# A change to a kernel

A Trainium2 kernel in raw Bass. Each change is traced through the code before it is run; then its result is given, and at the end why.

## The kernel

This version passes the check below.

~~~python
from contextlib import ExitStack
import concourse.bass as bass
from concourse import mybir
P = 128
Q = 32
F32 = mybir.dt.float32
I32 = mybir.dt.int32
ACT = mybir.ActivationFunctionType
ALU = mybir.AluOpType
def dlrm_tower(nc, dense, ids, tables, w_top1, b_top1, w_top2, b_top2, w_top3, out):
    B, D = dense.shape
    F = len(tables)
    NF = F + 1
    H1, H2 = w_top1.shape[1], w_top2.shape[1]
    U = 4
    BLOCKS = B // (U * P)
    BS = U * P
    NG = 4
    NCOL = 28
    CH = NCOL // 4
    TG = 4
    TGROUPS = -(-NF // TG)
    UG = 8
    UNITS = P // (NG * UG)
    N1, N2 = H1 // P, H2 // P
    assert D == P and F < NCOL <= Q and B == BLOCKS * BS
    with ExitStack() as ctx:
        def sb(name, shape, dt=F32):
            return ctx.enter_context(nc.sbuf_tensor(name, shape, dt))
        def psum(name, shape):
            return ctx.enter_context(nc.psum_tensor(name, shape, F32))
        def sem(name):
            return ctx.enter_context(nc.semaphore(name))
        ident = sb("ident", [P, P])
        ids_sb = sb("ids_sb", [P, U, F], I32)
        rows = sb("rows", [P, U, NF, D])
        xt = sb("xt", [P, 2, P, Q])
        dense_t = sb("dense_t", [P, BS])
        feat = sb("feat", [P, CH, BS])
        w1_pairs = sb("w1_pairs", [P, CH, H1])
        w1_dense = sb("w1_dense", [P, 2, H1])
        w1_x = sb("w1_x", [P, H1])
        w2 = sb("w2", [P, N1, H2])
        w3 = sb("w3", [P, N2])
        b1 = sb("b1", [P, N1])
        b2 = sb("b2", [P, N2])
        h1 = sb("h1", [P, N1, BS])
        h2 = sb("h2", [P, N2, BS])
        y = sb("y", [1, B])
        ps_t = [psum(f"ps_t{i}", [P, TG * P]) for i in range(2)]
        ps_g = [psum(f"ps_g{i}", [P, UG, P]) for i in range(2)]
        ps_m = [psum(f"ps_m{i}", [P, BS]) for i in range(2)]
        ident_zero, ident_ready = sem("ident_zero"), sem("ident_ready")
        pads_ready = sem("pads_ready")
        w1_zero, w1_loaded, w1_summed = sem("w1_zero"), sem("w1_loaded"), sem("w1_summed")
        wx_loaded, wr_loaded = sem("wx_loaded"), sem("wr_loaded")
        ids_loaded = [sem(f"ids_loaded{u}") for u in range(U)]
        dense_loaded = [sem(f"dense_loaded{u}") for u in range(U)]
        gathered = [sem(f"gathered{u}") for u in range(U)]
        tiles_begun = sem("tiles_begun")
        slot_free = sem("slot_free")
        t_ready = [sem(f"t_ready{i}") for i in range(2)]
        t_free = [sem(f"t_free{i}") for i in range(2)]
        g_ready = sem("g_ready")
        g_free = [sem(f"g_free{i}") for i in range(2)]
        m_ready = [sem(f"m_ready{i}") for i in range(2)]
        m_free = [sem(f"m_free{i}") for i in range(2)]
        y_stored = sem("y_stored")
        block = ctx.enter_context(nc.Block())
        def pair_row(a, b):
            return D + F + a * (F - 1) - a * (a - 1) // 2 + b - a - 1
        @block.gpsimd
        def _(pool):
            pool.wait_ge(ident_zero, 1)
            nc.gpsimd.affine_select(out=ident[:, :], in_=ident[:, :], compare_op=ALU.not_equal, fill=1.0,
                                    base=0, pattern=[[-1, P]], channel_multiplier=1).then_inc(ident_ready, 1)
            with pool.Fori(0, BLOCKS) as s:
                for u in range(U):
                    pool.wait_ge(ids_loaded[u], 16 * (s + 1))
                    pool.wait_ge(slot_free, U * s + u + 1)
                    pool.sem_inc(tiles_begun, 1)
                    for f in range(F):
                        pool.indirect_dma_start(
                            rows[:, u, f, :], None, tables[f],
                            bass.IndirectOffsetOnAxis(ids_sb[:, u, f:f + 1], 0)).then_inc(gathered[u], 16)
        @block.sync
        def _(sp):
            with sp.Fori(0, BLOCKS) as s:
                for u in range(U):
                    sp.wait_ge(slot_free, U * s + u + 1)
                    sp.dma_start(ids_sb[:, u, :], ids[bass.ds(s * BS + u * P, P), :]).then_inc(ids_loaded[u], 16)
                    sp.dma_start(rows[:, u, F, :], dense[bass.ds(s * BS + u * P, P), :])\
                        .then_inc(dense_loaded[u], 16)
            sp.wait_ge(y_stored, 16 * BLOCKS)
        def move_transposed(eng, copy, parity, s, u):
            for k in range(TGROUPS):
                m = TGROUPS * u + k
                if m % 2 != parity:
                    continue
                n = min(TG, NF - TG * k)
                eng.wait_ge(t_ready[parity], TGROUPS * U // 2 * s + m // 2 + 1)
                src = ps_t[parity][:, 0:n * P].rearrange("p (f b) -> p b f", f=n)
                if k == TGROUPS - 1:
                    copy(dense_t[:, u * P:(u + 1) * P], ps_t[parity][:, (n - 1) * P:n * P])
                copy(xt[:, u % 2, :, TG * k:TG * k + n], src).then_inc(t_free[parity], 1)
        def move_gram(eng, copy, mine, quads, s, u):
            for v in range(UNITS):
                eng.wait_ge(g_ready, UNITS * (U * s + u) + v + 1)
                for q in quads:
                    for j in range(4):
                        src = ps_g[v % 2][Q * q:Q * q + Q, :, q * NCOL:(q + 1) * NCOL]\
                            .rearrange("p i (c j) -> p j i c", j=4)[:, j]
                        b = u * P + v * NG * UG + q
                        dst = feat[Q * j:Q * j + Q, :, b:b + NG * (UG - 1) + 1:NG].rearrange("p c i -> p i c")
                        last = copy(dst, src)
                last.then_inc(g_free[mine], 1)
        @block.vector
        def _(dve):
            nc.vector.memset(ident[:, :], 0.0).then_inc(ident_zero, 1)
            dve.sem_inc(slot_free, U)
            dve.sem_inc(t_free[0], 1)
            dve.sem_inc(g_free[0], 2)
            dve.sem_inc(m_free[1], 1)
            nc.vector.memset(xt[:, :, :, NF:Q], 0.0).then_inc(pads_ready, 1)
            nc.vector.memset(w1_pairs[:, :, :], 0.0).then_inc(w1_zero, 1)
            dve.wait_ge(wx_loaded, 32)
            nc.vector.tensor_tensor(w1_x[:, :], w1_dense[:, 0, :], w1_dense[:, 1, :], ALU.add)\
                .then_inc(w1_summed, 1)
            dve.wait_ge(wr_loaded, 16 * (N1 + N2 + N2 + 1))
            with dve.Fori(0, BLOCKS) as s:
                for u in range(U):
                    move_transposed(dve, nc.vector.tensor_copy, 0, s, u)
                    move_gram(dve, nc.vector.tensor_copy, 0, (0, 1), s, u)
                for k, (dst, bias) in enumerate([(h1[:, 1], b1[:, 1:2]), (h1[:, 3], b1[:, 3:4]),
                                                 (h2[:, 1], b2[:, 1:2])]):
                    dve.wait_ge(m_ready[1], 3 * s + k + 1)
                    nc.vector.tensor_scalar(dst, ps_m[1][:, :], bias, 0.0, ALU.add, ALU.max)\
                        .then_inc(m_free[1], 1)
        @block.scalar
        def _(act):
            act.sem_inc(t_free[1], 1)
            act.sem_inc(g_free[1], 2)
            act.sem_inc(m_free[0], 1)
            act.dma_start(w1_dense[:, 0, :], w_top1[0:D, :]).then_inc(wx_loaded, 16)
            act.dma_start(w1_dense[:, 1, :], w_top1[w_top1.shape[0] - D:, :]).then_inc(wx_loaded, 16)
            act.wait_ge(w1_zero, 1)
            for a in range(F - 1):
                c, j = a // 4, a % 4
                act.dma_start(w1_pairs[Q * j + a + 1:Q * j + F, c, :],
                              w_top1[pair_row(a, a + 1):pair_row(a, F - 1) + 1, :]).then_inc(w1_loaded, 16)
            for j in range(4):
                n = len(range(j, F, 4))
                act.dma_start(w1_pairs[Q * j + F:Q * j + F + 1, 0:n, :],
                              w_top1[D + j:D + F:4, :].unsqueeze(0)).then_inc(w1_loaded, 16)
            act.dma_start(w2[:, :, :], w_top2.rearrange("(k p) n -> p k n", p=P)).then_inc(wr_loaded, 16)
            for k in range(N2):
                act.dma_start(w3[:, k:k + 1], w_top3[k * P:(k + 1) * P, :]).then_inc(wr_loaded, 16)
            for k in range(N1):
                act.dma_start(b1[:, k:k + 1], b_top1[k * P:(k + 1) * P].unsqueeze(1)).then_inc(wr_loaded, 16)
            for k in range(N2):
                act.dma_start(b2[:, k:k + 1], b_top2[k * P:(k + 1) * P].unsqueeze(1)).then_inc(wr_loaded, 16)
            act.wait_ge(wr_loaded, 16 * (N1 + N2 + N2 + 1))
            with act.Fori(0, BLOCKS) as s:
                for u in range(U):
                    move_transposed(act, nc.scalar.copy, 1, s, u)
                    move_gram(act, nc.scalar.copy, 1, (2, 3), s, u)
                for k, (dst, bias) in enumerate([(h1[:, 0], b1[:, 0:1]), (h1[:, 2], b1[:, 2:3]),
                                                 (h2[:, 0], b2[:, 0:1])]):
                    act.wait_ge(m_ready[0], 4 * s + k + 1)
                    nc.scalar.activation(dst, ps_m[0][:, :], ACT.Relu, bias=bias).then_inc(m_free[0], 1)
                act.wait_ge(m_ready[0], 4 * s + 4)
                nc.scalar.copy(y[:, bass.ds(s * BS, BS)], ps_m[0][0:1, :]).then_inc(m_free[0], 1)
                act.wait_ge(m_free[0], 4 * s + 5)
                act.dma_start(out[bass.ds(s * BS, BS), :].rearrange("b o -> o b"),
                              y[:, bass.ds(s * BS, BS)]).then_inc(y_stored, 16)
        @block.tensor
        def _(pe):
            pe.wait_ge(ident_ready, 1)
            pe.wait_ge(pads_ready, 1)
            with pe.Fori(0, BLOCKS) as s:
                for u in range(U):
                    pe.wait_ge(dense_loaded[u], 16 * (s + 1))
                    pe.wait_ge(gathered[u], 16 * F * (s + 1))
                    for k in range(TGROUPS):
                        m = TGROUPS * u + k
                        pe.wait_ge(t_free[m % 2], TGROUPS * U // 2 * s + m // 2 + 1)
                        for i in range(min(TG, NF - TG * k)):
                            last = nc.tensor.transpose(ps_t[m % 2][:, i * P:(i + 1) * P],
                                                       rows[:, u, TG * k + i, :], ident[:, :])
                        last.then_inc(t_ready[m % 2], 1)
                    for i in range(2):
                        pe.wait_ge(t_free[i], TGROUPS * U // 2 * s + (TGROUPS * (u + 1) + 1 - i) // 2 + 1)
                    for v in range(UNITS):
                        for i in range(2):
                            pe.wait_ge(g_free[i], UNITS * U * s + UNITS * u + v + 1)
                        for i in range(UG):
                            b = (v * UG + i) * NG
                            last = nc.tensor.matmul(
                                ps_g[v % 2][:, i, 0:NG * NCOL],
                                xt[:, u % 2, b:b + NG, :],
                                xt[:, u % 2, b:b + NG, 0:NCOL], start=True, stop=True)
                            if v == 0 and i == 0:
                                last.then_inc(slot_free, 1)
                        last.then_inc(g_ready, 1)
                pe.wait_ge(w1_summed, 1)
                pe.wait_ge(w1_loaded, 16 * (F - 1 + 4))
                pe.wait_ge(wr_loaded, 16 * (N1 + N2 + N2 + 1))
                for i in range(2):
                    pe.wait_ge(g_free[i], UNITS * U * (s + 1) + 2)
                for n in range(N1):
                    per = 4 if n % 2 == 0 else 3
                    pe.wait_ge(m_free[n % 2], per * s + n // 2 + 1)
                    nc.tensor.matmul(ps_m[n % 2][:, :], w1_x[:, n * P:(n + 1) * P], dense_t[:, :],
                                     start=True, stop=False)
                    for c in range(CH):
                        last = nc.tensor.matmul(ps_m[n % 2][:, :], w1_pairs[:, c, n * P:(n + 1) * P],
                                                feat[:, c, :], start=False, stop=(c == CH - 1))
                    last.then_inc(m_ready[n % 2], 1)
                for i in range(2):
                    pe.wait_ge(m_free[i], (4 - i) * s + 3)
                for n in range(N2):
                    for k in range(N1):
                        last = nc.tensor.matmul(ps_m[n][:, :], w2[:, k, n * P:(n + 1) * P], h1[:, k, :],
                                                start=(k == 0), stop=(k == N1 - 1))
                    last.then_inc(m_ready[n], 1)
                for i in range(2):
                    pe.wait_ge(m_free[i], (4 - i) * s + 4)
                for k in range(N2):
                    last = nc.tensor.matmul(ps_m[0][0:1, :], w3[:, k:k + 1], h2[:, k, :],
                                            start=(k == 0), stop=(k == N2 - 1))
                last.then_inc(m_ready[0], 1)
_TABLES = 26
_INS = (["r_dense_features", "ids"] + [f"tbl_{f}" for f in range(_TABLES)]
        + ["W_top1", "b_top1", "W_top2", "b_top2", "W_top3"])
def kernel(**inputs):
    import numpy as np
    import concourse.bacc as bacc
    from concourse.bass_utils import run_bass_kernel_spmd
    nc = bacc.Bacc("TRN2", target_bir_lowering=False, num_devices=1)
    arrays, ap = {}, {}
    for name in _INS:
        a = np.ascontiguousarray(inputs[name])
        arrays[f"in_{name}"] = a
        ap[name] = nc.dram_tensor(f"in_{name}", a.shape, mybir.dt.from_np(a.dtype), kind="ExternalInput").ap()
    out = nc.dram_tensor("out_y", (inputs["ids"].shape[0], 1), F32, kind="ExternalOutput").ap()
    dlrm_tower(nc, ap["r_dense_features"], ap["ids"], [ap[f"tbl_{f}"] for f in range(_TABLES)],
               ap["W_top1"], ap["b_top1"], ap["W_top2"], ap["b_top2"], ap["W_top3"], out)
    r = run_bass_kernel_spmd(nc, [arrays], core_ids=[0])
    return r.results[0]["out_y"]
~~~

## The check

Each version is built for the chip and then run in the instruction-level simulator with its race detector on. The run must end, and the outputs must be finite and agree with the reference within bounds. A version can fail by a data race, a semaphore race, a deadlock, NaN or inf, wrong values, a read of memory that it has not written, or a refusal by the build. The simulator fills memory that was never written with NaN and refuses most reads of bytes that still belong to an earlier tile. The race detector takes semaphore waits and drains, with what follows from them, as order. Queue order serves between TensorE's matmuls and transposes, except in the row-tile case below; on another engine it does not order a compute instruction's write after an earlier compute instruction's read, whatever the distance. It also counts as data races, when nothing orders them, two engines on one PSUM bank and 32-partition quadrant, reads included; two matmuls from different row tiles of one tiling mode into one bank and quadrant; and two Pool instructions in which different Q7 cores both read or both write the same 16 partitions, the cores being counted from each operand's start partition. A wait on an engine's compute instruction covers its earlier compute instructions. Most reads of SBUF or PSUM bytes last written under another tensor's name are refused, padding included.

## Change 1, to the kernel above

~~~diff
--- before.py
+++ after.py
@@ -4,26 +4,47 @@
 P = 128
 Q = 32
 F32 = mybir.dt.float32
+F32R = mybir.dt.float32r
 I32 = mybir.dt.int32
 ACT = mybir.ActivationFunctionType
 ALU = mybir.AluOpType
-def dlrm_tower(nc, dense, ids, tables, w_top1, b_top1, w_top2, b_top2, w_top3, out):
+PICKED = (2, 3, 17, 18, 19, 21)
+def runs(fields):
+    out = []
+    for at, f in enumerate(fields):
+        if out and out[-1][1] + out[-1][2] == f:
+            out[-1][2] += 1
+        else:
+            out.append([at, f, 1])
+    return out
+def dlrm_tower(nc, dense, ids, ids_t, tables, w_top1, b_top1, w_top2, b_top2, w_top3, out):
     B, D = dense.shape
     F = len(tables)
     NF = F + 1
     H1, H2 = w_top1.shape[1], w_top2.shape[1]
     U = 4
-    BLOCKS = B // (U * P)
     BS = U * P
+    BLOCKS = B // BS
     NG = 4
     NCOL = 28
     CH = NCOL // 4
-    TG = 4
-    TGROUPS = -(-NF // TG)
     UG = 8
     UNITS = P // (NG * UG)
     N1, N2 = H1 // P, H2 // P
-    assert D == P and F < NCOL <= Q and B == BLOCKS * BS
+    turned = [f for f in range(NF) if f not in PICKED]
+    TG = 4
+    TGROUPS = -(-len(turned) // TG)
+    NT = TGROUPS * U // 2
+    NP = len(PICKED)
+    V = tables[PICKED[0]].shape[0]
+    VC = 8
+    VP = V // VC
+    RING = 4
+    lots = [list(range(-(-NP * u // U), -(-NP * (u + 1) // U))) for u in range(U)]
+    OH = [len(range(i, NP, 2)) for i in range(2)]
+    PER = [OH[0] + 4, OH[1] + 3]
+    assert all(tables[f].shape[0] == V for f in PICKED) and V == VC * VP and VP <= P and VC % RING == 0
+    assert D == P and F < NCOL <= Q and B == BLOCKS * BS and TGROUPS * U % 2 == 0 and BLOCKS > 1
     with ExitStack() as ctx:
         def sb(name, shape, dt=F32):
             return ctx.enter_context(nc.sbuf_tensor(name, shape, dt))
@@ -32,9 +53,17 @@
         def sem(name):
             return ctx.enter_context(nc.semaphore(name))
         ident = sb("ident", [P, P])
-        ids_sb = sb("ids_sb", [P, U, F], I32)
-        rows = sb("rows", [P, U, NF, D])
-        xt = sb("xt", [P, 2, P, Q])
+        ids_sb = sb("ids_sb", [P, B // P, F], I32)
+        ids_now = sb("ids_now", [P, U, F], I32)
+        rows = sb("rows", [P, U, len(turned), D])
+        xt = sb("xt", [P, P, Q])
+        looked = sb("looked", [P, 2, NP, BS])
+        raw = sb("raw", [VP, 2, VC, D])
+        tbl_hi = sb("tbl_hi", [VP, 2, VC, D], F32R)
+        tbl_lo = sb("tbl_lo", [VP, 2, VC, D], F32R)
+        ids_row = sb("ids_row", [P, 2, BS], I32)
+        onehot = sb("onehot", [VP, RING, BS], F32R)
+        row_no = sb("row_no", [P, VC])
         dense_t = sb("dense_t", [P, BS])
         feat = sb("feat", [P, CH, BS])
         w1_pairs = sb("w1_pairs", [P, CH, H1])
@@ -51,14 +80,21 @@
         ps_g = [psum(f"ps_g{i}", [P, UG, P]) for i in range(2)]
         ps_m = [psum(f"ps_m{i}", [P, BS]) for i in range(2)]
         ident_zero, ident_ready = sem("ident_zero"), sem("ident_ready")
+        row_no_ready = sem("row_no_ready")
         pads_ready = sem("pads_ready")
         w1_zero, w1_loaded, w1_summed = sem("w1_zero"), sem("w1_loaded"), sem("w1_summed")
         wx_loaded, wr_loaded = sem("wx_loaded"), sem("wr_loaded")
-        ids_loaded = [sem(f"ids_loaded{u}") for u in range(U)]
+        ids_loaded, ids_copied = sem("ids_loaded"), sem("ids_copied")
+        tiles_begun = sem("tiles_begun")
         dense_loaded = [sem(f"dense_loaded{u}") for u in range(U)]
         gathered = [sem(f"gathered{u}") for u in range(U)]
-        tiles_begun = sem("tiles_begun")
         slot_free = sem("slot_free")
+        raw_loaded = [sem(f"raw_loaded{i}") for i in range(2)]
+        hi_ready, lo_ready = sem("hi_ready"), sem("lo_ready")
+        ids_ready = sem("ids_ready")
+        onehot_ready = sem("onehot_ready")
+        onehot_begun = sem("onehot_begun")
+        filled = sem("filled")
         t_ready = [sem(f"t_ready{i}") for i in range(2)]
         t_free = [sem(f"t_free{i}") for i in range(2)]
         g_ready = sem("g_ready")
@@ -69,40 +105,62 @@
         block = ctx.enter_context(nc.Block())
         def pair_row(a, b):
             return D + F + a * (F - 1) - a * (a - 1) // 2 + b - a - 1
+        def m_base(i, s):
+            return PER[i] * s + OH[i]
+        def before(k):
+            return 2 if k >= 2 else k + NP - max(x for x in range(NP) if x % 2 == k % 2)
         @block.gpsimd
         def _(pool):
             pool.wait_ge(ident_zero, 1)
             nc.gpsimd.affine_select(out=ident[:, :], in_=ident[:, :], compare_op=ALU.not_equal, fill=1.0,
                                     base=0, pattern=[[-1, P]], channel_multiplier=1).then_inc(ident_ready, 1)
+            nc.gpsimd.iota(row_no[:, :], pattern=[[1, VC]], base=0, channel_multiplier=VC,
+                           allow_small_or_imprecise_dtypes=True).then_inc(row_no_ready, 1)
+            pool.wait_ge(ids_loaded, 16)
             with pool.Fori(0, BLOCKS) as s:
                 for u in range(U):
-                    pool.wait_ge(ids_loaded[u], 16 * (s + 1))
                     pool.wait_ge(slot_free, U * s + u + 1)
+                    nc.gpsimd.tensor_copy(ids_now[:, u, :], ids_sb[:, U * s + u, :]).then_inc(ids_copied, 1)
+                    pool.wait_ge(ids_copied, U * s + u + 1)
                     pool.sem_inc(tiles_begun, 1)
-                    for f in range(F):
+                    for at, f in enumerate(turned[:-1]):
                         pool.indirect_dma_start(
-                            rows[:, u, f, :], None, tables[f],
-                            bass.IndirectOffsetOnAxis(ids_sb[:, u, f:f + 1], 0)).then_inc(gathered[u], 16)
+                            rows[:, u, at, :], None, tables[f],
+                            bass.IndirectOffsetOnAxis(ids_now[:, u, f:f + 1], 0)).then_inc(gathered[u], 16)
         @block.sync
         def _(sp):
-            with sp.Fori(0, BLOCKS) as s:
-                for u in range(U):
-                    sp.wait_ge(slot_free, U * s + u + 1)
-                    sp.dma_start(ids_sb[:, u, :], ids[bass.ds(s * BS + u * P, P), :]).then_inc(ids_loaded[u], 16)
-                    sp.dma_start(rows[:, u, F, :], dense[bass.ds(s * BS + u * P, P), :])\
-                        .then_inc(dense_loaded[u], 16)
+            def load_lookup(blk, k, first=False):
+                b, f = k % 2, PICKED[k]
+                if not (first and k < 2):
+                    sp.wait_ge(onehot_ready, VC * (NP * blk + k - before(k) + 1))
+                src = tables[f].rearrange("(p c) d -> p c d", c=VC)
+                most = VP // 16 * 16
+                sp.dma_start(raw[0:most, b], src[0:most]).then_inc(raw_loaded[b], 16)
+                sp.dma_start(raw[most:VP, b], src[most:VP]).then_inc(raw_loaded[b], 16)
+                sp.dma_start(ids_row[:, b, :], ids_t[f:f + 1, bass.ds(blk * BS, BS)].broadcast_to([P, BS]))\
+                    .then_inc(raw_loaded[b], 16)
+            sp.dma_start(ids_sb[:, :, :], ids.rearrange("(t p) f -> p t f", p=P)).then_inc(ids_loaded, 16)
+            for k in range(NP):
+                load_lookup(0, k, first=True)
+            with sp.Fori(0, BLOCKS - 1) as s:
+                for k in range(NP):
+                    load_lookup(s + 1, k)
             sp.wait_ge(y_stored, 16 * BLOCKS)
         def move_transposed(eng, copy, parity, s, u):
             for k in range(TGROUPS):
                 m = TGROUPS * u + k
                 if m % 2 != parity:
                     continue
-                n = min(TG, NF - TG * k)
-                eng.wait_ge(t_ready[parity], TGROUPS * U // 2 * s + m // 2 + 1)
-                src = ps_t[parity][:, 0:n * P].rearrange("p (f b) -> p b f", f=n)
-                if k == TGROUPS - 1:
-                    copy(dense_t[:, u * P:(u + 1) * P], ps_t[parity][:, (n - 1) * P:n * P])
-                copy(xt[:, u % 2, :, TG * k:TG * k + n], src).then_inc(t_free[parity], 1)
+                group = turned[TG * k:TG * k + TG]
+                bank = ps_t[parity]
+                eng.wait_ge(t_ready[parity], NT * s + m // 2 + 1)
+                if F in group:
+                    at = group.index(F)
+                    copy(dense_t[:, u * P:(u + 1) * P], bank[:, at * P:(at + 1) * P])
+                for at, f, n in runs(group):
+                    last = copy(xt[:, :, f:f + n],
+                                bank[:, at * P:(at + n) * P].rearrange("p (f b) -> p b f", f=n))
+                last.then_inc(t_free[parity], 1)
         def move_gram(eng, copy, mine, quads, s, u):
             for v in range(UNITS):
                 eng.wait_ge(g_ready, UNITS * (U * s + u) + v + 1)
@@ -114,33 +172,100 @@
                         dst = feat[Q * j:Q * j + Q, :, b:b + NG * (UG - 1) + 1:NG].rearrange("p c i -> p i c")
                         last = copy(dst, src)
                 last.then_inc(g_free[mine], 1)
+        def move_looked(eng, copy, i, blk, base, ks):
+            for k in ks:
+                if k % 2 == i:
+                    eng.wait_ge(m_ready[i], base + k // 2 + 1)
+                    copy(looked[:, blk % 2, k, :], ps_m[i][:, :]).then_inc(m_free[i], 1)
         @block.vector
         def _(dve):
+            def make_onehots(blk, base, ks):
+                for k in ks:
+                    r, b = NP * blk + k, k % 2
+                    dve.wait_ge(hi_ready, r + 1)
+                    nc.vector.tensor_tensor(tbl_lo[:, b], raw[:, b], tbl_hi[:, b].bitcast(F32), ALU.subtract)\
+                        .then_inc(lo_ready, 1)
+                    dve.wait_ge(ids_ready, r + 1)
+                    for c in range(VC):
+                        dve.wait_ge(onehot_begun, VC * r + c + 1)
+                        nc.vector.tensor_scalar(onehot[:, c % RING, :], ps_t[b][0:VP, :], row_no[0:VP, c:c + 1],
+                                                None, ALU.is_equal).then_inc(onehot_ready, 1)
+                move_looked(dve, nc.vector.tensor_copy, 1, blk, base, ks)
+            def block_steps(s, look):
+                for u in range(U):
+                    move_transposed(dve, nc.vector.tensor_copy, 0, s, u)
+                    if look:
+                        make_onehots(s + 1, m_base(1, s), lots[u])
+                    move_gram(dve, nc.vector.tensor_copy, 0, (0, 1), s, u)
+                at = m_base(1, s) + (OH[1] if look else 0)
+                for k, (dst, bias) in enumerate([(h1[:, 1], b1[:, 1:2]), (h1[:, 3], b1[:, 3:4]),
+                                                 (h2[:, 1], b2[:, 1:2])]):
+                    dve.wait_ge(m_ready[1], at + k + 1)
+                    nc.vector.tensor_scalar(dst, ps_m[1][:, :], bias, 0.0, ALU.add, ALU.max)\
+                        .then_inc(m_free[1], 1)
             nc.vector.memset(ident[:, :], 0.0).then_inc(ident_zero, 1)
             dve.sem_inc(slot_free, U)
             dve.sem_inc(t_free[0], 1)
             dve.sem_inc(g_free[0], 2)
             dve.sem_inc(m_free[1], 1)
-            nc.vector.memset(xt[:, :, :, NF:Q], 0.0).then_inc(pads_ready, 1)
+            dve.sem_inc(onehot_begun, RING - 1)
+            nc.vector.memset(xt[:, :, NF:Q], 0.0).then_inc(pads_ready, 1)
             nc.vector.memset(w1_pairs[:, :, :], 0.0).then_inc(w1_zero, 1)
+            dve.wait_ge(row_no_ready, 1)
+            for k in range(0, NP, 2):
+                make_onehots(0, 0, range(k, min(k + 2, NP)))
             dve.wait_ge(wx_loaded, 32)
             nc.vector.tensor_tensor(w1_x[:, :], w1_dense[:, 0, :], w1_dense[:, 1, :], ALU.add)\
                 .then_inc(w1_summed, 1)
             dve.wait_ge(wr_loaded, 16 * (N1 + N2 + N2 + 1))
-            with dve.Fori(0, BLOCKS) as s:
-                for u in range(U):
-                    move_transposed(dve, nc.vector.tensor_copy, 0, s, u)
-                    move_gram(dve, nc.vector.tensor_copy, 0, (0, 1), s, u)
-                for k, (dst, bias) in enumerate([(h1[:, 1], b1[:, 1:2]), (h1[:, 3], b1[:, 3:4]),
-                                                 (h2[:, 1], b2[:, 1:2])]):
-                    dve.wait_ge(m_ready[1], 3 * s + k + 1)
-                    nc.vector.tensor_scalar(dst, ps_m[1][:, :], bias, 0.0, ALU.add, ALU.max)\
-                        .then_inc(m_free[1], 1)
+            with dve.Fori(0, BLOCKS - 1) as s:
+                block_steps(s, True)
+            block_steps(BLOCKS - 1, False)
         @block.scalar
         def _(act):
+            def block_steps(s, look):
+                for u in range(U):
+                    move_transposed(act, nc.scalar.copy, 1, s, u)
+                    for i in range(2):
+                        act.wait_ge(m_free[i], m_base(i, s) + 1)
+                    for at, f, n in runs(PICKED):
+                        last = nc.scalar.copy(xt[:, :, f:f + n],
+                                              looked[:, s % 2, at:at + n, u * P:(u + 1) * P]
+                                              .rearrange("p f b -> p b f"))
+                    last.then_inc(filled, 1)
+                    if look:
+                        split_tables(s, u)
+                    move_gram(act, nc.scalar.copy, 1, (2, 3), s, u)
+                    if look:
+                        act.dma_start(rows[:, u, len(turned) - 1, :],
+                                      dense[bass.ds((s + 1) * BS + u * P, P), :]).then_inc(dense_loaded[u], 16)
+                at = m_base(0, s) + (OH[0] if look else 0)
+                for k, (dst, bias) in enumerate([(h1[:, 0], b1[:, 0:1]), (h1[:, 2], b1[:, 2:3]),
+                                                 (h2[:, 0], b2[:, 0:1])]):
+                    act.wait_ge(m_ready[0], at + k + 1)
+                    nc.scalar.activation(dst, ps_m[0][:, :], ACT.Relu, bias=bias).then_inc(m_free[0], 1)
+                act.wait_ge(m_ready[0], at + 4)
+                nc.scalar.copy(y[:, bass.ds(s * BS, BS)], ps_m[0][0:1, :]).then_inc(m_free[0], 1)
+                act.wait_ge(m_free[0], at + 5)
+                act.dma_start(out[bass.ds(s * BS, BS), :].rearrange("b o -> o b"),
+                              y[:, bass.ds(s * BS, BS)]).then_inc(y_stored, 16)
+            def split_tables(s, u):
+                done = [NT * s + len([m for m in range(TGROUPS * (u + 1)) if m % 2 == i]) + 1 for i in range(2)]
+                for k in lots[u]:
+                    b = k % 2
+                    act.wait_ge(raw_loaded[b], 48 * (OH[b] * (s + 1) + k // 2 + 1))
+                    act.wait_ge(m_ready[b], m_base(b, s) + k // 2)
+                    nc.scalar.copy(tbl_hi[:, b], raw[:, b]).then_inc(hi_ready, 1)
+                    act.wait_ge(t_free[b], done[b])
+                    act.wait_ge(onehot_ready, VC * (NP * (s + 1) + k - before(k) + 1))
+                    nc.scalar.copy(ps_t[b][:, :], ids_row[:, b, :]).then_inc(ids_ready, 1)
+                move_looked(act, nc.scalar.copy, 0, s + 1, m_base(0, s), lots[u])
             act.sem_inc(t_free[1], 1)
             act.sem_inc(g_free[1], 2)
             act.sem_inc(m_free[0], 1)
+            for u in range(U):
+                act.dma_start(rows[:, u, len(turned) - 1, :], dense[u * P:(u + 1) * P, :])\
+                    .then_inc(dense_loaded[u], 16)
             act.dma_start(w1_dense[:, 0, :], w_top1[0:D, :]).then_inc(wx_loaded, 16)
             act.dma_start(w1_dense[:, 1, :], w_top1[w_top1.shape[0] - D:, :]).then_inc(wx_loaded, 16)
             act.wait_ge(w1_zero, 1)
@@ -159,76 +284,98 @@
                 act.dma_start(b1[:, k:k + 1], b_top1[k * P:(k + 1) * P].unsqueeze(1)).then_inc(wr_loaded, 16)
             for k in range(N2):
                 act.dma_start(b2[:, k:k + 1], b_top2[k * P:(k + 1) * P].unsqueeze(1)).then_inc(wr_loaded, 16)
+            for k in range(NP):
+                b = k % 2
+                act.wait_ge(raw_loaded[b], 48 * (k // 2 + 1))
+                if k >= 2:
+                    act.wait_ge(m_ready[b], k // 2)
+                nc.scalar.copy(tbl_hi[:, b], raw[:, b]).then_inc(hi_ready, 1)
+                if k >= 2:
+                    act.wait_ge(onehot_ready, VC * (k - 1))
+                nc.scalar.copy(ps_t[b][:, :], ids_row[:, b, :]).then_inc(ids_ready, 1)
+                if k % 2 and k > 0:
+                    move_looked(act, nc.scalar.copy, 0, 0, 0, [k - 1])
+            if NP % 2:
+                move_looked(act, nc.scalar.copy, 0, 0, 0, [NP - 1])
             act.wait_ge(wr_loaded, 16 * (N1 + N2 + N2 + 1))
-            with act.Fori(0, BLOCKS) as s:
-                for u in range(U):
-                    move_transposed(act, nc.scalar.copy, 1, s, u)
-                    move_gram(act, nc.scalar.copy, 1, (2, 3), s, u)
-                for k, (dst, bias) in enumerate([(h1[:, 0], b1[:, 0:1]), (h1[:, 2], b1[:, 2:3]),
-                                                 (h2[:, 0], b2[:, 0:1])]):
-                    act.wait_ge(m_ready[0], 4 * s + k + 1)
-                    nc.scalar.activation(dst, ps_m[0][:, :], ACT.Relu, bias=bias).then_inc(m_free[0], 1)
-                act.wait_ge(m_ready[0], 4 * s + 4)
-                nc.scalar.copy(y[:, bass.ds(s * BS, BS)], ps_m[0][0:1, :]).then_inc(m_free[0], 1)
-                act.wait_ge(m_free[0], 4 * s + 5)
-                act.dma_start(out[bass.ds(s * BS, BS), :].rearrange("b o -> o b"),
-                              y[:, bass.ds(s * BS, BS)]).then_inc(y_stored, 16)
+            with act.Fori(0, BLOCKS - 1) as s:
+                block_steps(s, True)
+            block_steps(BLOCKS - 1, False)
         @block.tensor
         def _(pe):
-            pe.wait_ge(ident_ready, 1)
-            pe.wait_ge(pads_ready, 1)
-            with pe.Fori(0, BLOCKS) as s:
+            def look_up(blk, base, ks):
+                for k in ks:
+                    r, b = NP * blk + k, k % 2
+                    pe.wait_ge(m_free[b], base[b] + k // 2 + 1)
+                    pe.wait_ge(hi_ready, r + 1)
+                    pe.wait_ge(lo_ready, r + 1)
+                    for c in range(VC):
+                        pe.wait_ge(onehot_ready, VC * r + c + 1)
+                        nc.tensor.matmul(ps_m[b][:, :], tbl_hi[:, b, c, :], onehot[:, c % RING, :],
+                                         start=(c == 0), stop=False).then_inc(onehot_begun, 1)
+                        last = nc.tensor.matmul(ps_m[b][:, :], tbl_lo[:, b, c, :], onehot[:, c % RING, :],
+                                                start=False, stop=(c == VC - 1))
+                    last.then_inc(m_ready[b], 1)
+            def block_steps(s, look):
                 for u in range(U):
                     pe.wait_ge(dense_loaded[u], 16 * (s + 1))
-                    pe.wait_ge(gathered[u], 16 * F * (s + 1))
+                    pe.wait_ge(gathered[u], 16 * (len(turned) - 1) * (s + 1))
                     for k in range(TGROUPS):
                         m = TGROUPS * u + k
-                        pe.wait_ge(t_free[m % 2], TGROUPS * U // 2 * s + m // 2 + 1)
-                        for i in range(min(TG, NF - TG * k)):
+                        pe.wait_ge(t_free[m % 2], NT * s + m // 2 + 1)
+                        for i in range(min(TG, len(turned) - TG * k)):
                             last = nc.tensor.transpose(ps_t[m % 2][:, i * P:(i + 1) * P],
                                                        rows[:, u, TG * k + i, :], ident[:, :])
                         last.then_inc(t_ready[m % 2], 1)
+                    if look:
+                        look_up(s + 1, [m_base(i, s) for i in range(2)], lots[u])
                     for i in range(2):
-                        pe.wait_ge(t_free[i], TGROUPS * U // 2 * s + (TGROUPS * (u + 1) + 1 - i) // 2 + 1)
+                        pe.wait_ge(t_free[i], NT * s + (TGROUPS * (u + 1) + 1 - i) // 2 + 1)
+                    pe.wait_ge(filled, U * s + u + 1)
                     for v in range(UNITS):
                         for i in range(2):
                             pe.wait_ge(g_free[i], UNITS * U * s + UNITS * u + v + 1)
                         for i in range(UG):
                             b = (v * UG + i) * NG
-                            last = nc.tensor.matmul(
-                                ps_g[v % 2][:, i, 0:NG * NCOL],
-                                xt[:, u % 2, b:b + NG, :],
-                                xt[:, u % 2, b:b + NG, 0:NCOL], start=True, stop=True)
+                            last = nc.tensor.matmul(ps_g[v % 2][:, i, 0:NG * NCOL], xt[:, b:b + NG, :],
+                                                    xt[:, b:b + NG, 0:NCOL], start=True, stop=True)
                             if v == 0 and i == 0:
                                 last.then_inc(slot_free, 1)
                         last.then_inc(g_ready, 1)
-                pe.wait_ge(w1_summed, 1)
-                pe.wait_ge(w1_loaded, 16 * (F - 1 + 4))
-                pe.wait_ge(wr_loaded, 16 * (N1 + N2 + N2 + 1))
                 for i in range(2):
                     pe.wait_ge(g_free[i], UNITS * U * (s + 1) + 2)
+                at = [m_base(i, s) + (OH[i] if look else 0) for i in range(2)]
                 for n in range(N1):
-                    per = 4 if n % 2 == 0 else 3
-                    pe.wait_ge(m_free[n % 2], per * s + n // 2 + 1)
-                    nc.tensor.matmul(ps_m[n % 2][:, :], w1_x[:, n * P:(n + 1) * P], dense_t[:, :],
+                    i = n % 2
+                    pe.wait_ge(m_free[i], at[i] + n // 2 + 1)
+                    nc.tensor.matmul(ps_m[i][:, :], w1_x[:, n * P:(n + 1) * P], dense_t[:, :],
                                      start=True, stop=False)
                     for c in range(CH):
-                        last = nc.tensor.matmul(ps_m[n % 2][:, :], w1_pairs[:, c, n * P:(n + 1) * P],
+                        last = nc.tensor.matmul(ps_m[i][:, :], w1_pairs[:, c, n * P:(n + 1) * P],
                                                 feat[:, c, :], start=False, stop=(c == CH - 1))
-                    last.then_inc(m_ready[n % 2], 1)
+                    last.then_inc(m_ready[i], 1)
                 for i in range(2):
-                    pe.wait_ge(m_free[i], (4 - i) * s + 3)
+                    pe.wait_ge(m_free[i], at[i] + 3)
                 for n in range(N2):
                     for k in range(N1):
                         last = nc.tensor.matmul(ps_m[n][:, :], w2[:, k, n * P:(n + 1) * P], h1[:, k, :],
                                                 start=(k == 0), stop=(k == N1 - 1))
                     last.then_inc(m_ready[n], 1)
                 for i in range(2):
-                    pe.wait_ge(m_free[i], (4 - i) * s + 4)
+                    pe.wait_ge(m_free[i], at[i] + 4)
                 for k in range(N2):
                     last = nc.tensor.matmul(ps_m[0][0:1, :], w3[:, k:k + 1], h2[:, k, :],
                                             start=(k == 0), stop=(k == N2 - 1))
                 last.then_inc(m_ready[0], 1)
+            look_up(0, [0, 0], range(NP))
+            pe.wait_ge(ident_ready, 1)
+            pe.wait_ge(pads_ready, 1)
+            pe.wait_ge(w1_summed, 1)
+            pe.wait_ge(w1_loaded, 16 * (F - 1 + 4))
+            pe.wait_ge(wr_loaded, 16 * (N1 + N2 + N2 + 1))
+            with pe.Fori(0, BLOCKS - 1) as s:
+                block_steps(s, True)
+            block_steps(BLOCKS - 1, False)
 _TABLES = 26
 _INS = (["r_dense_features", "ids"] + [f"tbl_{f}" for f in range(_TABLES)]
         + ["W_top1", "b_top1", "W_top2", "b_top2", "W_top3"])
@@ -237,13 +384,14 @@
     import concourse.bacc as bacc
     from concourse.bass_utils import run_bass_kernel_spmd
     nc = bacc.Bacc("TRN2", target_bir_lowering=False, num_devices=1)
+    given = {name: np.ascontiguousarray(inputs[name]) for name in _INS}
+    given["ids_t"] = np.ascontiguousarray(given["ids"].T)
     arrays, ap = {}, {}
-    for name in _INS:
-        a = np.ascontiguousarray(inputs[name])
+    for name, a in given.items():
         arrays[f"in_{name}"] = a
         ap[name] = nc.dram_tensor(f"in_{name}", a.shape, mybir.dt.from_np(a.dtype), kind="ExternalInput").ap()
-    out = nc.dram_tensor("out_y", (inputs["ids"].shape[0], 1), F32, kind="ExternalOutput").ap()
-    dlrm_tower(nc, ap["r_dense_features"], ap["ids"], [ap[f"tbl_{f}"] for f in range(_TABLES)],
+    out = nc.dram_tensor("out_y", (given["ids"].shape[0], 1), F32, kind="ExternalOutput").ap()
+    dlrm_tower(nc, ap["r_dense_features"], ap["ids"], ap["ids_t"], [ap[f"tbl_{f}"] for f in range(_TABLES)],
                ap["W_top1"], ap["b_top1"], ap["W_top2"], ap["b_top2"], ap["W_top3"], out)
     r = run_bass_kernel_spmd(nc, [arrays], core_ids=[0])
     return r.results[0]["out_y"]
~~~

### Trace

1. The hunks, in order.
- Constants: F32R, PICKED (6 fields), `runs`, and new sizes. F=26 gives NF=27; `turned` has 21 fields, TGROUPS=6, NT=12, NP=6, OH=[3,3], PER=[7,6], lots=[0,1],[2],[3,4],[5].
- Buffers: ids_sb holds every tile. ids_now, looked, raw, tbl_hi, tbl_lo, ids_row, onehot and row_no are new. xt loses its second copy, and rows shrinks to 21 fields.
- Semaphores: row_no_ready, ids_copied, raw_loaded, hi_ready, lo_ready, ids_ready, onehot_ready, onehot_begun, filled.
- Pool: iota, ids_now copy, 20 gathers per tile.
- SP: table and id loads.
- move_transposed goes by runs; move_looked is added.
- Vector: low halves, one-hots, odd looked copies. Scalar: high halves, ids into ps_t, even looked copies, fills of xt, dense loads.
- Tensor: look_up into ps_m; weight waits move before the loop.
- Host: ids_t.

2. Space. `h1[:, 3]` and `h2[:, 1]` suggest N1=4, N2=2. Bytes per partition: rows 43008, looked 24576, xt 16384, feat and w1_pairs 14336 each, raw, tbl_hi, tbl_lo and onehot 8192 each, h1 8192, ids_row, w1_dense, w2 and h2 4096 each, and small ones, about 175000, plus ids_sb and y. B is not printed; at 2048 these add 9856, giving about 181 KiB of 208. PSUM is 2+4+2 banks, as before.

3. Does the lookup compute the right rows? `"(p c) d -> p c d"` puts row 8p+c at raw[p, c]. The iota gives row_no[p,c]=8p+c. The one-hot compares ids for 512 samples with that column, and the matmul yields [D, 512], the layout of a transposed field. Chunk 0's high matmul has start=True and the other fifteen add. hi + lo restores nearly all of fp32, and 0 and 1 are exact. Both operands are F32R and written as F32R. The arithmetic holds.

4. Are raw and ids_row overwritten too soon? `before(k)` is 2 for every k: k=0 gives 0+6-4, k=1 gives 1+6-5. The load for lookup r waits `onehot_ready` ≥ 8(r-1), so lookups through r-2 have all one-hots. Vector did `tbl_lo` from raw before those and waited hi_ready and ids_ready, so the Scalar reads are covered. Each load adds 48; Scalar waits 48, 96, 144 in the prologue, then 48*(3+0+1)=192 at s=0. The next load on that semaphore cannot be issued before the earlier wait passed, so 48 cannot be met by a mixture. VP is not printed; a multiple of 16 would make `raw[most:VP]` empty, which the printed lines do not decide.

5. Ring of four one-hots. Chunk g waits `onehot_begun` ≥ g+1 with 3 given, so Tensor has completed the high matmul of chunk g-3. Does that cover the low matmul of chunk g-4? Tensor completes in order and g-4's low matmul precedes g-3's high one. Chunk 3 needs one begun, chunk 8 needs six; each depends only on an older one-hot. Neither a race nor a cycle.

6. tbl_hi and tbl_lo. Scalar writes tbl_hi[b] after m_ready[b] ≥ base+k//2, the end of the previous lookup in b. Tensor had waited lo_ready, so Vector's read of the old tbl_hi is inside that chain. Vector writes tbl_lo after hi_ready. Covered.

7. ps_t now carries ids as well. Scalar waits `t_free[b]` ≥ done, 12s+3(u+1)+1: for s=0,u=0 this is 4, one given plus three groups. It also waits onehot_ready through lookup r-2, so Vector has left that bank. Can Tensor transpose into it while Vector still reads? Before the next tile Tensor runs look_up, whose `pe.wait_ge(onehot_ready, VC * r + c + 1)` reaches the last chunk. The PSUM page's rule of keeping engines apart by bank is met. All 128 partitions are written first. Scalar writes fp32 to PSUM and Vector takes one PSUM input, both legal.

8. ps_m counts. After the prologue m_ready=[3,3], m_free=[4,4]. At s=0 look_up k=0 waits 4, k=2 waits 5 after lookup 0 is moved. Then at=6: L1 waits 7 and 8, L2 waits 9, the last layer 10; y raises m_free[0] to 11 and Scalar waits at+5=11. At s=1 the bases are 10 and 9, so waits 11 and 10 are met exactly. In the last block at=base, and both engines use the same formula. Counts agree.

9. xt with one copy. Could Scalar's fill or Vector's move reach xt while the previous gram matmuls read it? Both follow a t_ready wait of the same tile, raised by transposes issued after those matmuls, and matmuls complete in order. Scalar's fill follows its odd groups. Gram waits t_free on both banks and `filled`. Runs write 0-1, 4-16, 20, 22-26 in pieces; fills write 2-3, 17-19, 21; pads 27-31. Every column is written.

10. looked. Reads of half s%2 wait m_free[i] ≥ m_base+1, which includes all odd copies by Vector and even ones by Scalar. The write to half (s+1)%2 is after m_ready from matmuls issued after Tensor waited `filled` for block s-1. Ordered, even within Scalar's own queue.

11. Rows and ids. Pool copies ids_now[:, u] after slot_free, which Tensor raises after waiting all 20 gathers of the former tile; the offsets are no longer read. Pool waits ids_copied before its gathers. Dense goes to rows[:, u, 20] after g_ready for that tile, behind its transposes; counts are 16(s+1), with no prefetch in the last block.

12. Is there a cycle between Scalar, Vector and Tensor? Prologue: Scalar supplies lookups 0 and 1, then waits m_ready[0]=1; Vector makes both sets and moves lookup 1; Tensor runs 0, 1, then 2 on m_free[0]=2. In a block, u=2 takes 3 and 4: they need m_ready[1] from lookup 1 and m_ready[0] from lookup 2, both of earlier tiles. Scalar fills xt before split_tables, and Vector moves its groups before the one-hots. No cycle. The moved weight waits still precede the first L1 matmul, and w1_summed comes after Vector's prologue, which needs nothing later from Tensor.

13. Weighing. Remaining doubts are builder matters: `s % 2` and `U * s + u` as indices, the shape V, and F32R operands. The riskiest new access is Scalar's id write into ps_t beside transposes, closed by `act.wait_ge(t_free[b], done[b])` and Tensor's onehot_ready wait. No race, cycle or miscount was found, so a pass is the forecast.

Verdict before the run: it passes the check (chance of passing: 83 in 100).

### Result

The version passed the check.

## Why change 1 passed

A near version deadlocked:

~~~text
DeadlockException: Deadlock detected!
simulate(): machine quiescent with 11 timeline(s) still parked — deadlock:
  Core 0: DVE waits for PE, PE waits for DVE.
  The program has branches, so an instruction said to be still to come may never run.
  Core 0: DVE is stuck at I-542 (TensorScalarPtr, kernel.py:191): onehot_begun (Sem127) is 27 and must be >= 28. PE I-2218 (Matmult, kernel.py:313) would add 1, but comes 2 instructions after I-2216, where PE is stuck; 71 more instructions would add to it.
[cut]
~~~

From that version to this one:

~~~diff
--- before.py
+++ after.py
@@ -213,5 +213,6 @@
             nc.vector.memset(w1_pairs[:, :, :], 0.0).then_inc(w1_zero, 1)
             dve.wait_ge(row_no_ready, 1)
-            make_onehots(0, 0, range(NP))
+            for k in range(0, NP, 2):
+                make_onehots(0, 0, range(k, min(k + 2, NP)))
             dve.wait_ge(wx_loaded, 32)
             nc.vector.tensor_tensor(w1_x[:, :], w1_dense[:, 0, :], w1_dense[:, 1, :], ALU.add)\
~~~

The place easiest to break is the prologue. `look_up` starts lookup k only after `pe.wait_ge(m_free[b], base[b] + k // 2 + 1)`; lookup 3 needs m_free[1] at 2: one from `dve.sem_inc(m_free[1], 1)`, one from Vector's move of lookup 1. That move stands at the end of `make_onehots`.

The near version made all six lookups' one-hots in one call, so no odd lookup was moved before all of them were made. The ring allows only 3 chunks ahead: `dve.sem_inc(onehot_begun, RING - 1)`. Lookups 0 to 2 begin 24 chunks, giving 27. Chunk 3 of lookup 3 waits for 8*3+3+1=28, the printed stop. It needs lookup 3's first high matmul. Tensor's own wait is not printed; likely it is m_free[1] at 2, which Vector would raise only later.

`for k in range(0, NP, 2):` calls `make_onehots` for two lookups at a time. Lookup 1 is moved before any one-hot of lookup 3, and lookup 3 before any of lookup 5. In the loop, lots [0,1], [2], [3,4], [5] never hold two lookups of one parity. The rule comes from the code's waits and each engine's program order; the message shows the cycle.

The trace in hindsight. The forecast was right. Step 12 decided it: "Vector makes both sets and moves lookup 1" is the order that the near version lacked. It followed Tensor only to lookup 2 on m_free[0], leaving lookup 3's wait for m_free[1] at 2 unnamed.

Step 5 is false in "each depends only on an older one-hot". Chunk 27 needs the high matmul of chunk 24, and that also waits for m_free[1] at 2, so the ring alone does not exclude a cycle.

Step 13 named the id write into ps_t as riskiest; the near run points to the move of odd lookups instead. The pass settles, for the tested shapes, step 4's doubt about `raw[most:VP]` and step 13's about indices, V and F32R operands in build and simulator. A chip run is not run.

To carry over. When a producer fills a short ring and also empties the accumulator that the ring's consumer needs, count how far it can run before that emptying copy; here the copy of lookup 1 has to come before the one-hots of lookup 3 exhaust the ring.
